# A change to a kernel

A Trainium2 kernel in raw Bass. Each change is traced through the code before it is run; then its result is given, and at the end why.

## The inputs

From the reference program:

~~~python
kernel_name = 'mk_macaron_d1_jaxref_r8_df53ac'
_drawn_inputs = setup_inputs
def setup_inputs(seed: int=0):
    np.random.seed(seed)
    _w = jnp.asarray
    def _L0_attn_setup():
        import jax, jax.numpy as jnp
        import numpy as np
        B, T, D, H = (64, 64, 128, 128)
        key = jax.random.key(seed)
        k1, k2, k3 = jax.random.split(key, 3)
        scale = 0.02
        return {'x': jax.random.normal(k1, (B, T, D), dtype=jnp.float32), 'Wi': jax.random.normal(k2, (H, D), dtype=jnp.float32) * scale, 'bi': jnp.zeros((H,), dtype=jnp.float32), 'Wh': jax.random.normal(k3, (H, H), dtype=jnp.float32) * scale, 'bh': jnp.zeros((H,), dtype=jnp.float32)}
    _L0_attn_in = _L0_attn_setup()
    def _L0_ffn_setup():
        import jax, jax.numpy as jnp
        import numpy as np
        B, T, D, E = (4, 128, 128, 8)
        HD = 4 * D
        key = jax.random.key(seed)
        k1, k2, k3, k4 = jax.random.split(key, 4)
        std = 0.5 * D ** (-0.5)
        bound = 3.0 ** 0.5 * std
        x = jax.random.normal(k1, (B, T, D), dtype=jnp.float32)
        router_w = jax.random.normal(k2, (E, D), dtype=jnp.float32) * 0.02
        expert_fc = jax.random.uniform(k3, (E, D, HD), dtype=jnp.float32, minval=-bound, maxval=bound)
        expert_proj = jax.random.normal(k4, (E, D, HD), dtype=jnp.float32) * 0.02
        return {'x': x, 'router_w': router_w, 'expert_fc': expert_fc, 'expert_proj': expert_proj}
    _L0_ffn_in = _L0_ffn_setup()
    _d = {'L0_attn_x': _L0_attn_in['x'], 'L0_attn_Wi': _L0_attn_in['Wi'], 'L0_attn_bi': _L0_attn_in['bi'], 'L0_attn_Wh': _L0_attn_in['Wh'], 'L0_attn_bh': _L0_attn_in['bh'], 'L0_ffn_router_w': _L0_ffn_in['router_w'], 'L0_ffn_expert_fc': _L0_ffn_in['expert_fc'], 'L0_ffn_expert_proj': _L0_ffn_in['expert_proj']}
    _x0 = _d['L0_attn_x']
    _d['L0_attn_x'] = jax.random.normal(jax.random.fold_in(jax.random.key(seed), 1), (16, 512, 128), dtype=_x0.dtype)
    del _x0
    return _d
def setup_inputs(seed=0):
    import zlib
    import numpy as np
    out = dict(_drawn_inputs(seed))
    spreads = {'L0_attn_bi': (0.0, 0.1), 'L0_attn_bh': (0.0, 0.1)}
    factors = {}
    for name, (base, spread) in spreads.items():
        noise = np.random.default_rng([zlib.crc32(name.encode()), seed]).standard_normal(out[name].shape)
        drawn = base * np.exp(spread * noise) if base else spread * noise
        out[name] = jnp.asarray(drawn.astype(out[name].dtype))
    for name, factor in factors.items():
        out[name] = (out[name] * factor).astype(out[name].dtype)
    return out
~~~

## The kernel

This version passes the check below. Parts that the changes do not touch are left out, as marked.

~~~python
from contextlib import ExitStack
import concourse.bass as bass
from concourse import mybir
F32 = mybir.dt.float32
BF16 = mybir.dt.bfloat16
I32 = mybir.dt.int32
U32 = mybir.dt.uint32
ALU = mybir.AluOpType
ACT = mybir.ActivationFunctionType
AX_X = mybir.AxisListType.X
P = 128
EPS = 1e-5
B, T, D, E, HD = 16, 512, 128, 8, 512
HC = HD // P
TH = P // B
UNIT = 32
UR = UNIT * B // P
NU = T // UNIT
NT = NU * UR
BEAT = 4
# ... lines 21 to 33 stand in the diff
NORMED = 2
# ... lines 35 to 51 stand in the diff
        self.index, self.second, self.u0, self.nu, self.grain = index, second, u0, nu, grain
        self.units = range(u0, u0 + nu)
        self.n0, self.J = u0 * UR, nu * UR
        self.S = self.J + E - 1
        self.V = nu // grain
# ... lines 57 to 62 stand in the diff
class Middle:
    def __init__(self, index, u0, nu):
        self.index, self.u0, self.nu = index, u0, nu
        self.units = range(u0, u0 + nu)
        self.n0, self.J = u0 * UR, nu * UR
# ... lines 68 to 75 stand in the diff
    u = hot_no(r, i) - HOTS
    q = r if u >= r.u0 else r.former
    return q, u - (q.u0 if q else 0)
def lay_out():
    routes, u = [], 0
    for nu, grain in zip(FIRST, GRAIN):
# ... lines 82 to 94 stand in the diff
        u += nu
# ... lines 96 to 102 stand in the diff
    middle_of = {u: m for m in middles for u in m.units}
    route_of = {u: r for r in first for u in r.units}
    element = lambda n: 0.15 + 0.00104 * n
    def dve_time(piece):
        what, key = piece[0], piece[1] if len(piece) > 1 else None
        if what in ("stats", "mstats"):
# ... lines 109 to 115 left out
        if what == "slots":
            small, large, rows = (element(n) + 0.034 for n in (key.V * E, key.V * E * E, key.J * E))
            scan = key.nu.bit_length() * (element(key.nu * E) + 0.034)
# ... lines 119 to 125 stand in the diff
            return 2 * element(key.S)
        if what == "place":
# ... lines 128 to 160 left out
        return out
    beats, pool_order, sp_items, order = [], [], [], []
# ... lines 163 to 169 stand in the diff
    ev.update({("in", u): at for u, at in enumerate(ARRIVE["rows"])})
    scattered, gathered = {}, {}
    tiles1 = [(r, k) for r in first for k in range(r.S)]
    at1 = at2 = 0
# ... lines 174 to 184 stand in the diff
        if not owner.second:
            return ahead_of(owner) * 2.0 - PR["lat1"] if owner.index else -900
        return ahead_of(owner) * PR["beat"] - PR["lat2"] - owner.J * (ROW + 0.6) - (PR["last"] if owner.last else 0)
    def urgency(job):
        what = job[1][0][0]
        if what == "centre":
            return -700
        if what in ("stats", "scale"):
# ... lines 193 to 199 left out
        what, key = p[1][:2]
# ... lines 201 to 214 left out
    def pool_until(limit):
        nonlocal pool_free
        while pool_wait:
# ... lines 218 to 230 left out
            else:
# ... lines 232 to 238 left out
                elif what == "fetch":
                    ev["load", key] = at + 0.1
                else:
# ... lines 242 to 248 stand in the diff
    def possible(piece):
        what, key = piece[0], piece[1] if len(piece) > 1 else None
# ... lines 251 to 272 left out
        if what == "turn":
            if lg_owner not in (None, key.index) or len(logits_of) >= 2 and logits_of[-2] not in ev:
# ... lines 275 to 281 stand in the diff
            former = key.former if not key.second else None if key.u0 else first[-1]
            if former and known("slots", former, 10) is None:
# ... lines 284 to 291 left out
        if what in ("eq", "hot"):
# ... lines 293 to 314 left out
    def candidate():
# ... lines 316 to 319 left out
        if at1 < len(tiles1):
            a = ev.get(("table", tiles1[at1][0]))
# ... lines 322 to 329 stand in the diff
    def matmuls(n, columns, need):
        nonlocal pe, clock, begun, busy, moved
        at = max(pe, need)
        for _ in range(n):
            while at >= begun + WINDOW:
                clock = 0.5 if moved < 12 and clock == 1.0 else 1.0 if busy > 0.95 * WINDOW else clock
                begun, busy, moved = begun + WINDOW, 0.0, 0.0
            d = max(SUB, columns * 2 / 2400) * (1 if clock == 1.0 else SLOW)
            busy, moved = busy + d, moved + columns / 128
# ... lines 339 to 341 left out
    def play(b, last, after):
# ... lines 343 to 346 left out
        def on_pe():
# ... lines 348 to 350 left out
            def turn(i):
                p = b.turns[i]
                k = turns_of.index(p)
# ... lines 354 to 364 stand in the diff
                    at = matmuls(2, 256, need[0])
                if half:
# ... lines 367 to 470 left out
        def on_dve():
# ... lines 472 to 491 left out
            for p in b.dve:
                what, key = p[0], p[1] if len(p) > 1 else None
                src = {"pick": lambda: ("logits", key, key.J // 4 - 1), "eq": lambda: ("index",) + hot_before(key, p[2]) if hot_no(key, p[2]) >= HOTS else None, "bias": lambda: ("xi", key), "add": lambda: ("gath", key),
# ... lines 495 to 505 left out
        while any(q[1] is not None for q in queue.values()):
# ... lines 507 to 514 left out
    behind = None
    while at1 < len(tiles1) or at2 < TILES2 or t < T or jobs or pool_wait or line or tile is not None or behind is not None:
        b = Beat(len(beats))
        b.tile, b.start = tile, pe
        while len(line) < DEPTH:
# ... lines 520 to 529 left out
            else:
                at1 += 1
                pool_wait.append((choice[1], ("fetch", g)))
        after = line.pop(0) if line and ev.get(("load", line[0]), 1e9) <= pe + PR["load"] else None
# ... lines 534 to 538 left out
        dve_at = max(dve, pe) + (0.2 * busy_tile * (n > 0) + 0.6 * busy_tile + 0.2 * (behind is not None))
        act_at = max(act, pe) + 0.1 * n + 0.66 * ((behind is not None) + (after is not None))
# ... lines 541 to 552 stand in the diff
                    break
                on_pe = what in TURNS or what in ("logits", "xi", "rank", "index")
# ... lines 555 to 586 left out
        b.early = b.tile is None and behind is None and after is None and not at1 and not b.turns and not b.pe
        play(b, behind, after)
        for what, c in roots:
            pool_wait.append((ev["mstats", c, c.J // 4 - 1], (what, c)))
        for p in b.dve:
            r = p[1] if len(p) > 1 else None
            if p[0] == "slots" and p[2] == 9:
# ... lines 594 to 601 stand in the diff
            if r is None:
                pool_wait.append((ev["y", g], ("put", g)))
# ... lines 604 to 622 left out
        behind, tile = b.tile, after
# ... lines 624 to 630 left out
def build(nc, x_rows, x_cols, w_in, fc_in, proj_in, out):
    routes, middles = lay_out()
    first = [r for r in routes if not r.second]
    second = [r for r in routes if r.second]
    beats, tiles, pool_order, sp_order = plan(routes, middles)[:4]
# ... lines 636 to 638 left out
    route_of = {u: r for r in first for u in r.units}
# ... lines 640 to 660 left out
    logits_no = numbered([p for p in pe_pieces if p[0] == "logits"], lambda p: (p[1].index, p[2]))
# ... lines 662 to 664 left out
    with ExitStack() as ctx:
        def sb(name, shape, dt=F32):
            return ctx.enter_context(nc.sbuf_tensor(name, shape, dt))
        def psum(name, shape=(P, 512)):
            return ctx.enter_context(nc.psum_tensor(name, list(shape), F32))
        def sem(name):
            return ctx.enter_context(nc.semaphore(name))
        ys1_dram = [nc.dram_tensor(f"ys1_dram{r.index}", [r.S * P, D], F32).ap() for r in first]
        xs2_dram = nc.dram_tensor("xs2_dram", [(DUMMY + 1) * P, W], F32).ap()
        pay = sb("pay", [P, NT, W])
        hsT = sb("hsT", [P, (T + 1) * B])
        xn1 = sb("xn1", [P, NORMED, UR, D])
        xnT = sb("xnT", [P, ZRING, 512])
        back = sb("back", [P, BACK, UR, D])
        fc_sb = sb("fc_sb", [P, E * HD])
        projT = sb("projT", [P, E * HC * D])
        w_all = sb("w_all", [P, 2 * P + E + 2])
# ... lines 682 to 685 left out
        ident = sb("ident", [P, P])
        level = sb("level", [P, P])
        before = sb("before", [P, P], BF16)
# ... lines 689 to 691 left out
        kio = sb("kio", [P, P])
# ... lines 693 to 712 left out
        xrt = sb("xrt", [P, 2, 512])
# ... lines 714 to 719 left out
        pos = sb("pos", [P, 2, NT], I32)
        count = sb("count", [P, 2, PAD + max(FIRST), E])
        cum_i = sb("cum_i", [P, VMAX, E], I32)
        begun = sb("begun", [P, VMAX + 1, E], I32)
# ... lines 724 to 739 left out
        past_i = sb("past_i", [P, 1], I32)
        eoff = sb("eoff", [P, len(first)], I32)
# ... lines 742 to 748 stand in the diff
        full = sb("full", [P, NS + 1, E], I32)
        listed = sb("listed", [P, NS + 1])
# ... lines 751 to 756 left out
        beyond = sb("beyond", [P, WIN, E])
# ... lines 758 to 764 stand in the diff
        r_sb = sb("r_sb", [P, 2, HD])
# ... lines 766 to 768 left out
        mT = psum("mT")
        hp = psum("hp", (P, 2, 512))
# ... lines 771 to 778 stand in the diff
        s_dve, s_pool, s_idle = sem("s_dve"), sem("s_pool"), sem("s_idle")
        s_tr, s_evac = sem("s_tr"), sem("s_evac")
        s_stats, s_scale, s_root, s_norm = sem("s_stats"), sem("s_scale"), sem("s_root"), sem("s_norm")
        s_logits, s_oh, s_rank, s_pos = sem("s_logits"), sem("s_oh"), sem("s_rank"), sem("s_pos")
# ... lines 783 to 789 stand in the diff
        s_store = [sem(f"s_store{i}") for i in range(RING)]
        s_put = [sem(f"s_put{i}") for i in range(RING)]
        s_tx, s_xt, s_wst, s_m1, s_relu = sem("s_tx"), sem("s_xt"), sem("s_wst"), sem("s_m1"), sem("s_relu")
        s_sq, s_m2, s_y = sem("s_sq"), sem("s_m2"), sem("s_y")
        s_xi, s_bias, s_mm, s_h = sem("s_xi"), sem("s_bias"), sem("s_mm"), sem("s_h")
# ... lines 795 to 800 left out
        def raw(u):
            return hsT[:, B + u * 512:B + (u + 1) * 512]
        def row_in(w, n):
# ... lines 804 to 809 stand in the diff
            return z[:, u % 2, j * P + th * B:j * P + (th + 1) * B]
# ... lines 811 to 813 left out
        def put_landed(engine, g):
# ... lines 815 to 831 stand in the diff
                if k == 0:
                    sp.wait_ge(s_dummy, 16)
                if k == 0 or stage_of(k - 1) != i:
# ... lines 835 to 842 stand in the diff
                    if is_second[g - RING]:
                        put_landed(sp, g - RING)
                    else:
                        sp.wait_ge(s_tx, g - RING + 1)
                sp.dma_start(xs_sb[:, g % RING, :], xs2_dram[bass.ds(at, P), :]).then_inc(s_load[g % RING], 16)
            def store(g):
# ... lines 849 to 861 stand in the diff
                    sp.dma_start(projT[:, :], proj_in).then_inc(s_pr, 16)
            for what in sp_order:
# ... lines 864 to 869 left out
                elif what[0] == "dummy":
# ... lines 871 to 880 stand in the diff
        def _(pool):
            pool.memset(ident[:, :], 0.0).then_inc(s_pool, 1)
            pool.wait_ge(s_pool, 1)
            pool.affine_select(out=ident[:, :], in_=ident[:, :], compare_op=ALU.not_equal, fill=1.0, base=0,
                               pattern=[[-1, P]], channel_multiplier=1).then_inc(s_const, 1)
            pool.memset(hsT[:, 0:B], 0.0).then_inc(s_const, 1)
            pool.memset(before[:, :], 1.0).then_inc(s_pool, 1)
            pool.memset(ones[:, :], 1.0).then_inc(s_const, 1)
            pool.iota(kio_i[:, :], pattern=[[1, P]], base=0, channel_multiplier=0).then_inc(s_const, 1)
            pool.iota(part_i[:, :], pattern=[[0, 1]], base=0, channel_multiplier=1).then_inc(s_const, 1)
            pool.iota(ids_i[:, :], pattern=[[1, NT]], base=0, channel_multiplier=NT).then_inc(s_const, 1)
            pool.iota(time_i[:, :, :], pattern=[[UNIT, NU], [1, UR]], base=0, channel_multiplier=0).then_inc(s_const, 1)
            pool.wait_ge(s_pool, 2)
            pool.affine_select(out=before[:, :], in_=before[:, :], compare_op=ALU.is_gt, fill=0.0, base=0,
                               pattern=[[1, P]], channel_multiplier=-1).then_inc(s_const, 1)
            pool.memset(begun[:, 0, :], 0).then_inc(s_const, 1)
# ... lines 897 to 903 stand in the diff
            pool.memset(blank[:, IDX:IDX + 1], 1.0).then_inc(s_blank, 1)
            pool.wait_ge(s_pool, 3)
            links = [3]
            landed, rests = {}, [0]
            def root(c):
                v = veps[:, c.n0:c.n0 + c.J]
                pool.wait_ge(s_stats, 4 * stats_no["mstats", c.index, c.J // 4 - 1])
                pool.tensor_scalar(v, mv[:, 2, c.n0:c.n0 + c.J, 1], EPS, None, ALU.add).then_inc(s_pool, 1)
                links[0] += 1
                pool.wait_ge(s_pool, links[0])
                pool.tensor_tensor(rstd[:, c.n0:c.n0 + c.J], v, half[:, 0:c.J], ALU.pow).then_inc(s_root, 1)
            def make_hot(r, i):
                u = hot_no(r, i)
                pool.wait_ge(s_slots, slots_no[r.index])
                if u >= HOTS:
# ... lines 919 to 925 stand in the diff
                                       ALU.is_equal, ALU.mult).then_inc(s_hot, 1)
            def fetch(g):
# ... lines 928 to 935 left out
                pool.indirect_dma_start(
                    out=xs_sb[:, g % RING, 0:D], out_offset=None, in_=x_rows.rearrange("p (n d) -> (p n) d", d=D),
                    in_offset=bass.IndirectOffsetOnAxis(ap=index[:, r.index, k:k + 1].bitcast(U32), axis=0)).then_inc(s_fetch[g % RING], 16)
# ... lines 939 to 947 left out
            def gather(r, u, j):
                k = r.tiles_before(u)
                if j == 0:
# ... lines 951 to 955 left out
                    if u >= BACK:
                        pool.wait_ge(s_add, 4 * add_no[u - BACK])
# ... lines 958 to 964 stand in the diff
                    out=out.rearrange("b t d -> (b t) d"), in_=y_sb[:, g % RING, :], in_offset=None,
                    out_offset=bass.IndirectOffsetOnAxis(ap=xs_sb[:, g % RING, IDX:IDX + 1].bitcast(U32), axis=0),
                    bounds_check=B * T - 1, oob_is_err=False).then_inc(s_put[g % RING], 16)
# ... lines 968 to 986 left out
        def _(dve):
            chain, pieces = [0], [0]
            def link(ins):
                chain[0] += 1
                ins.then_inc(s_dve, 1)
                dve.wait_ge(s_dve, chain[0])
            def statistics(what, c, i):
                if what == "mstats":
                    w = 2
                elif c.second:
                    w = 1
# ... lines 998 to 1004 stand in the diff
                    dve.bn_stats(stats[:, at, j, :], row_in(w, c.n0 + 4 * i + j)).then_inc(s_dve, 1)
                chain[0] += 4
                dve.wait_ge(s_dve, chain[0])
                for j in range(4):
                    dve.bn_aggr(mv[:, w, c.n0 + 4 * i + j, :], stats[:, at, j, :]).then_inc(s_stats, 1)
            def scale(r):
                J, n0 = r.J, r.n0
# ... lines 1012 to 1042 left out
            def slots(r, part):
                J, S, V, nu, n, n0 = r.J, r.S, r.V, r.nu, r.J // r.V, r.n0
# ... lines 1045 to 1047 left out
                rows = lambda a: a[:, 0:V, :].unsqueeze(2).to_broadcast([P, V, n, E])
# ... lines 1049 to 1090 left out
                elif part == 9:
                    n1 = n0 + J
# ... lines 1093 to 1105 left out
            def make_hot(r, i):
# ... lines 1107 to 1111 left out
                for q in range(UR):
                    n = u * UR + q
                    dve.tensor_scalar(hot[:, u % HOTS, q, :], kio[:, :], slot_f[:, n:n + 1], ids[:, n:n + 1],
                                      ALU.is_equal, ALU.mult).then_inc(s_hotd, 1)
# ... lines 1116 to 1121 left out
                                  tile_f[:, u * UR:(u + 1) * UR].unsqueeze(2).to_broadcast([P, UR, S]), ALU.is_equal).then_inc(s_eq, 1)
            def make_table(r):
# ... lines 1124 to 1130 stand in the diff
                link(dve.tensor_tensor(posw[:, 0:J, :], posw[:, 0:J, :], oh[:, 0:J, :], ALU.mult))
                link(dve.tensor_reduce(posf[:, 0:J], posw[:, 0:J, :], AX_X, ALU.add))
# ... lines 1133 to 1143 stand in the diff
                    link(dve.tensor_reduce(begin[:, :], tmp8[:, :, :], AX_X, ALU.add))
                    link(dve.tensor_tensor(end[:, :], begin[:, :], fresh[:, :], ALU.add))
# ... lines 1146 to 1172 left out
            def finish(g):
# ... lines 1174 to 1176 left out
                if is_second[g]:
                    dve.scalar_tensor_tensor(out=y_sb[:, g % RING, :], in0=yp[:, 0:D], scalar=xs_sb[:, g % RING, SCL:SCL + 1],
                                             in1=xs_sb[:, g % RING, XR:XR + D], op0=ALU.mult, op1=ALU.add).then_inc(s_y, 1)
                else:
# ... lines 1181 to 1187 stand in the diff
                    dve.scalar_tensor_tensor(out=pay[:, n, XR:XR + D], in0=back[:, u % BACK, q, :], scalar=scales[:, n:n + 1],
                                             in1=row_in(0, n), op0=ALU.mult, op1=ALU.add).then_inc(s_add, 1)
# ... lines 1190 to 1194 left out
            def add_states(r, i):
                dve.wait_ge(s_tr, turn_no["hadd", r, i])
                v = pay[:, r.n0 + 4 * i:r.n0 + 4 * i + 4, XR:XR + D]
                dve.tensor_tensor(v, v, mT[:, :].rearrange("p (j d) -> p j d", d=D), ALU.add).then_inc(s_evac, 1)
            dve.wait_ge(s_const, 1)
# ... lines 1200 to 1206 stand in the diff
                              kio[:, 0:E].unsqueeze(2).to_broadcast([P, E, E]), ALU.is_lt).then_inc(s_kc, 1)
            dve.tensor_copy(ids[:, :], ids_i[:, :]).then_inc(s_kc, 1)
# ... lines 1209 to 1223 stand in the diff
                    statistics(*piece)
                elif what == "scale":
# ... lines 1226 to 1262 left out
        def _(act):
# ... lines 1264 to 1302 left out
            def evacuate(what, *key):
                n = turn_no[(what, *key)]
                act.wait_ge(s_tr, n)
                if what == "turn":
                    m = xrt_order.index((key[0].index, key[1]))
                    if m >= 2:
                        act.wait_ge(s_logits, logits_no[xrt_order[m - 2]])
                    dst = xrt[:, m % 2, :]
                elif what == "turn2":
                    if key[0] >= ZRING:
                        act.wait_ge(s_xi, key[0] - ZRING + 1)
# ... lines 1314 to 1320 stand in the diff
                if b.steps:
                    for i in range(BEAT):
# ... lines 1323 to 1348 left out
        def _(pe):
# ... lines 1350 to 1356 left out
            def turn(piece):
# ... lines 1358 to 1363 left out
                elif what == "turn2":
                    m = next(m for m in middles if key in m.units)
                    pe.wait_ge(s_norm, 4 * norm_no[m.index, key - m.u0])
                    transpose4(n, [xn1[:, key % NORMED, q, :] for q in range(4)])
                elif what == "hadd":
                    u = key.u0 + piece[2]
                    pe.wait_ge(s_h, (u + 1) * UNIT)
# ... lines 1371 to 1379 stand in the diff
                    if half == 0:
                        k = lg_order.index(r.index)
                        if i == 0 and k:
# ... lines 1383 to 1392 stand in the diff
            def rank(r):
                J, dst, n = r.J, bank(r), r.J * E
# ... lines 1395 to 1469 left out
            def step(t):
                if t % UNIT == 0:
                    pe.wait_ge(s_bias, t // UNIT + 1)
                if t:
# ... lines 1474 to 1481 stand in the diff
                else:
                    inputs(piece[1], half)
            pe.wait_ge(s_const, 2)
            pe.wait_ge(s_w, 16)
# ... lines 1486 to 1493 stand in the diff
                n = len(b.steps)
                products = [p for p in b.pe if p[0] in ("logits", "xi")]
# ... lines 1496 to 1526 left out
                for p in products:
                    split(p, 1)
# ... lines 1529 to 1535 stand in the diff
                    if p[0] == "rank":
# ... lines 1537 to 1542 left out
def _laid_out(x, Wi, bi, Wh, bh, router_w, expert_fc, expert_proj):
    import numpy as _np
    rows = x.reshape(B, NU, TH, UR, D).transpose(2, 0, 1, 3, 4).reshape(P, NT, D)
    cols = rows.transpose(2, 1, 0).reshape(D, NT * P)
    small = _np.concatenate([Wi.T, Wh.T, router_w.T, bi[:, None], bh[:, None]], axis=1)
    fc = expert_fc.transpose(1, 0, 2).reshape(D, E * HD)
    proj = expert_proj.reshape(E, D, HC, P).transpose(3, 0, 2, 1).reshape(P, E * HC * D)
    return {"x_rows": rows.reshape(P, NT * D), "x_cols": cols, "w_in": small, "fc_in": fc, "proj_in": proj}
def kernel(**inputs):
# ... lines 1552 to 1557 left out
    for name, a in _laid_out(*[_np.asarray(inputs[name]) for name in _INS]).items():
        a = _np.ascontiguousarray(a)
        arrays[f"in_{name}_dram"] = a
        args.append(nc.dram_tensor(f"in_{name}_dram", a.shape, _mybir.dt.from_np(a.dtype), kind="ExternalInput").ap())
    for i, (shape, dtype) in enumerate(_OUTS):
        dt = _mybir.dt.from_np(_np.dtype(dtype))
        args.append(nc.dram_tensor(f"out_{i}_dram", shape, dt, kind="ExternalOutput").ap())
# ... lines 1565 to 1567 left out
~~~

## The check

Each version is built for the chip and then run in the instruction-level simulator with its race detector on. The run must end, and the outputs must be finite and agree with the reference within bounds. A version can fail by a data race, a semaphore race, a deadlock, NaN or inf, wrong values, a read of memory that it has not written, or a refusal by the build. The simulator fills memory that was never written with NaN and refuses most reads of bytes that still belong to an earlier tile.

## Change 1, to the kernel above

~~~diff
--- before.py
+++ after.py
@@ -21,13 +21,14 @@
 FIRST = [4, 12]
 GRAIN = [1, 2]
 MIDDLE = [1] * 16
-SECOND = [8, 1, 1, 3, 2, 1]
+SECOND = [2, 2, 1, 3, 3, 1, 2, 1, 1]
 PAD = 8
 W = D + 3
 XR, IDX, EXP, SCL = 0, D, D + 1, D + 2
+POOLS = [15, 1]
+TILES2 = sum(UR * nu + E - 1 for nu in POOLS)
 REACH = NT * P + P
-DUMMY = E * REACH // P
-TILES2 = NT + E - 1
+DUMMY = len(POOLS) * E * REACH // P
 RING = 16
 ZRING = 4
 BACK = 3
@@ -35,17 +36,18 @@
 FILL = 256
 DEPTH = 4
 HOTS = 6
-IDLE = 16
+IDLE = 2
 REST = 0
 JMAX = UR * max(FIRST + SECOND)
 VMAX = max(n // g for n, g in zip(FIRST, GRAIN))
 SMAX = JMAX + E - 1
 FCS = 4
-COLS = 4
-FIRST_IN = [("cols", 0), ("fc", 0), ("fc", 1), ("fc", 2), ("fc", 3), ("cols", 1), ("proj",), ("cols", 2), ("cols", 3)]
-ARRIVE = {"cols": [6.5, 19.8, 33.0, 37.5], "fc": [8.7, 10.9, 13.1, 15.3], "proj": 28.5,
-          "rows": [39.0 + 1.4 * u for u in range(4)] + [50.0 + 2.5 * u for u in range(12)]}
-PR = {"lat1": 257.014, "lat2": 6.888, "lat3": 280.818, "last": 39.822, "hor": 22.162, "beat": 4.785, "put": 8.213, "dve": 3.168, "act": 0.985, "pe": 2.73, "early": 1.56, "load": 0.762, "hold": -180.402, "late": -51.474, "gather": -36.832, "scatter2": 97.23, "fetch": -64.725, "slack": -73.151}
+COLS = [[u] for u in range(FIRST[0])] + [list(range(u, min(u + 4, NU))) for u in range(FIRST[0], NU, 4)]
+LATER = range(FIRST[0], len(COLS))
+FIRST_IN = [("cols", i) for i in range(FIRST[0])] + [("landed",)] + [("fc", i) for i in range(FCS)] + [("proj",)] + [("cols", i) for i in LATER]
+ARRIVE = {"cols": [3.4 + 0.8 * i for i in range(FIRST[0])] + [23.0 + 3.2 * i for i in range(len(LATER))],
+          "fc": [10.0, 11.5, 13.0, 14.0], "proj": 20.0, "rows": [34.0 + 1.2 * u for u in range(FIRST[0])] + [45.0 + 2.0 * u for u in range(NU - FIRST[0])]}
+PR = {"lat1": 95.0, "lat2": 26.246, "lat3": 14.676, "last": -58.888, "hor": 122.796, "beat": 3.1, "put": 46.447, "dve": 2.11, "act": 0.464, "pe": 2.404, "early": 0.447, "load": 1.264, "hold": 6.94, "late": 11.096, "gather": 59.474, "scatter2": 102.401, "fetch": 10.0, "slack": 0.0}
 TURNS = ("turn", "turn2", "hadd", "centre")
 class Route:
     def __init__(self, index, second, u0, nu, grain=1):
@@ -57,6 +59,7 @@
         self.lo = self.hi = 0
         self.former = None
         self.last = second and u0 + nu == NU
+        self.pool, self.opens, self.closes, self.avail = 0, False, False, 0
     def tiles_before(self, u):
         v = (u - self.u0) // self.grain + 1
         return min(UR * self.grain * v + E - 1, self.S)
@@ -68,8 +71,10 @@
 class Beat:
     def __init__(self, at):
         self.at, self.tile, self.steps, self.turns, self.pe, self.dve, self.early = at, None, [], [], [], [], False
+def piece_of(u):
+    return next(i for i, units in enumerate(COLS) if u in units)
 def hot_by_dve(r, i):
-    return r.index == 0 and i % 2 == 0
+    return i % 4 != 3 if r.index == 0 else i % 2 == 0
 def hot_no(r, i):
     return r.u0 + i
 def hot_before(r, i):
@@ -82,13 +87,19 @@
         routes.append(Route(len(routes), False, u, nu, grain))
         routes[-1].former = routes[-2] if u else None
         u += nu
-    u = 0
-    for nu in SECOND:
-        r = Route(len(routes), True, u, nu)
-        r.lo = max(r.n0 - (E - 1), 0)
-        r.hi = TILES2 if r.last else r.n0 + r.J
-        u += nu
-        routes.append(r)
+    u = tiles = 0
+    for pool, units in enumerate(POOLS):
+        u1, row = u, u * UR
+        while u < u1 + units:
+            r = Route(len(routes), True, u, SECOND[len(routes) - len(FIRST)])
+            u += r.nu
+            r.pool, r.opens, r.closes = pool, r.u0 == u1, u == u1 + units
+            r.lo = tiles + max(r.n0 - row - (E - 1), 0)
+            r.hi = tiles + r.n0 - row + r.J + (E - 1 if r.closes else 0)
+            r.avail = r.hi if r.closes else r.hi - (E - 1)
+            routes.append(r)
+        assert u == u1 + units
+        tiles = r.hi
     middles, u = [], 0
     for nu in MIDDLE:
         middles.append(Middle(len(middles), u, nu))
@@ -96,7 +107,7 @@
     return routes, middles
 def plan(routes, middles):
     SUB, SIG, WIDE, SLOW = 0.1115, 0.327, 0.09, 1.9
-    ROW, LAND, WINDOW, HOT = 1.27 + REST / 900, 2.2, 3.413, 1.5
+    ROW, LAND, WINDOW, HOT = 1.26 + REST / 900, 2.2, 3.413, 3.4
     first = [r for r in routes if not r.second]
     second = [r for r in routes if r.second]
     last_stage = dict(zip(second[1:], second))
@@ -119,7 +130,7 @@
             return [scan, 4 * small, large, large + 2 * small, max(key.V - 1, 1) * small, 3 * small, 2 * rows, 2 * rows, 2 * rows,
                     rows + 4 * element(key.J) + 0.1, 2 * small + 0.2][piece[2]]
         if what == "hot":
-            return 1.45
+            return 1.2
         if what == "eq":
             return element(UR * key.S)
         if what == "table":
@@ -163,7 +174,7 @@
     pool_wait, pool_free = [], 6.0
     jobs = [[None, [("centre", i) for i in range(E)]]] + [[r, work(r)] for r in first for work in (deciding, scaling)]
     jobs += [[m, middle(m)] for m in middles]
-    pe, dve, act, t = 8.0, 6.0, 6.0, 0
+    pe, dve, act, t = 4.2, 5.5, 3.0, 0
     ev = {("proj",): ARRIVE["proj"]}
     ev.update({("cols", i): at for i, at in enumerate(ARRIVE["cols"])})
     ev.update({("fc", i): at for i, at in enumerate(ARRIVE["fc"])})
@@ -174,11 +185,11 @@
     line = []
     lg_owner, lg_last, lg_after, given = None, None, {}, set()
     turns_of, logits_of, est, held = [], [], {}, []
-    clock, begun, busy, moved = 1.0, 5.0, 3.0, 25.0
+    clock, begun, busy, moved = 1.0, 3.1, 1.1, 8.0
     def ahead_of(r):
         if not r.second:
             return sum(q.S for q in first[:r.index]) - at1
-        return len(tiles1) - at1 + max(last_stage[r].hi - (E - 1) - at2 if r.u0 else 0, 0)
+        return len(tiles1) - at1 + max(last_stage[r].avail - at2 if r.u0 else 0, 0)
     def spare(owner):
         if isinstance(owner, Middle):
             return (owner.u0 * UNIT - t) * 0.66 - PR["lat3"] if owner.u0 else -850
@@ -242,7 +253,7 @@
                     ev["free", key] = at
     def ready(r):
         rows = scattered.get(r.index, [])
-        if len(rows) < r.J + int(r.last):
+        if len(rows) < r.J + int(r.closes):
             return None
         known = ev.get(("list", r, 1))
         return None if known is None else max(rows + [known])
@@ -275,7 +286,7 @@
                 return None
             return ev.get(("hadd", key, piece[2]))
         if what == "logits":
-            return ev.get(("turn", key, piece[2]) if key.second else ("cols", (key.u0 + piece[2]) // COLS))
+            return ev.get(("turn", key, piece[2]) if key.second else ("cols", piece_of(key.u0 + piece[2])))
         if what == "pick":
             if piece[2]:
                 return known("pick", key, piece[2] - 1)
@@ -322,8 +333,8 @@
             if a is not None:
                 return tiles1[at1], max(a, free)
         if at2 < TILES2:
-            a = ready(next(r for r in second if r.last or at2 < r.hi - (E - 1)))
-            ahead = max([r.hi - (E - 1) for r in second if ready(r) is not None and not r.last], default=0) - at2
+            a = ready(next(r for r in second if at2 < r.avail))
+            ahead = max([r.avail for r in second if ready(r) is not None], default=0) - at2
             if a is not None and (t >= T or ahead > PR["hold"]):
                 return (None, at2), max(a, free, pe)
         return None
@@ -354,11 +365,11 @@
                 what, key = p[0], p[1]
                 src = {"turn": lambda: ("hadd", key, p[2]), "turn2": lambda: ("mnorm", middle_of[key], key - middle_of[key].u0),
                        "hadd": lambda: ("h", (key.u0 + p[2] + 1) * UNIT - 1), "centre": lambda: ("fc", key * FCS // E)}[what]()
-                yield src, turns_of[k - 1] if k else None
+                yield src, turns_of[k - 3 if what == "centre" else k - 1] if k >= (3 if what == "centre" else 1) else None
                 ev["tr", p] = matmuls(2, 512, need[0]) if what == "centre" else matmuls(4, 128, need[0])
             def split(p, half):
                 if p[0] == "logits":
-                    yield ("turn", p[1], p[2]) if p[1].second else ("cols", (p[1].u0 + p[2]) // COLS), lg_after.get(p[1].index)
+                    yield ("turn", p[1], p[2]) if p[1].second else ("cols", piece_of(p[1].u0 + p[2])), lg_after.get(p[1].index)
                     at = matmuls(4, 8, need[0])
                 else:
                     yield ("turn2", p[1]), ("h", UNIT * (p[1] - 1) - 1) if p[1] >= 2 else None
@@ -541,12 +552,15 @@
         until = max(pe_at, pe + 0.6 * n)
         dve_room, act_room, pe_room = until + PR["dve"], until + PR["act"], pe_at + PR["pe"]
         est, roots = {}, []
+        quiet = b.tile is None and behind is None and after is None and not n and not at1
         for job in sorted(jobs, key=urgency):
             while job[1] and not (busy_tile and n and urgency(job) > PR["hor"]):
                 piece = job[1][0]
                 what = piece[0]
                 at = possible(piece)
                 if at is None or what in TURNS and len(b.turns) == 2:
+                    break
+                if quiet and what in TURNS + ("logits", "rank", "index") and (b.turns or b.pe or at > pe + 0.2):
                     break
                 if what == "mroot":
                     roots.append(job[1].pop(0))
@@ -594,8 +608,8 @@
                 held += [(ev[p], "hot", r, i) for i in range(r.J // 4) if not hot_by_dve(r, i)]
             elif p[0] in ("place", "scale") and r.second and ("place", r) in ev and ("scale", r) in ev:
                 pool_wait.extend((max(ev["place", r], ev["scale", r]), ("scatter", r, j)) for j in range(r.J))
-            elif p[0] == "list" and p[2] == 0 and r.last:
-                sp_items.append((ev[p] - 1.0, ("close",)))
+            elif p[0] == "list" and p[2] == 0 and r.closes:
+                sp_items.append((ev[p] - 1.0, ("close", r.pool)))
                 scattered.setdefault(r.index, []).append(ev[p] + 9.0)
         if behind is not None:
             g, (r, k) = behind, order[behind]
@@ -742,7 +756,7 @@
         hot = sb("hot", [P, HOTS, UR, P])
         eqt = sb("eqt", [P, HOTS, UR, SMAX])
         index = sb("index", [P, len(first), SMAX], I32)
-        NS = len(second)
+        NS = len(second) + len(POOLS) - 1
         tmp8 = sb("tmp8", [P, E, E])
         total = sb("total", [P, NS + 1, E])
         rounded = sb("rounded", [P, E], I32)
@@ -758,7 +772,7 @@
         found = sb("found", [P, WIN])
         list_f = sb("list_f", [P, TILES2])
         list_i = sb("list_i", [P, TILES2], I32)
-        rest_i = sb("rest_i", [P, E], I32)
+        rest_i = sb("rest_i", [P, len(POOLS), E], I32)
         xs_sb = sb("xs_sb", [P, RING, W])
         xT_sb = sb("xT_sb", [P, 2, P])
         w_sb = sb("w_sb", [P, 2, HD])
@@ -771,8 +785,8 @@
         xTp, yp, lg = psum("xTp"), psum("yp"), psum("lg")
         s_w, s_pr = sem("s_w"), sem("s_pr")
         s_fc = [sem(f"s_fc{i}") for i in range(FCS)]
-        s_cols = [sem(f"s_cols{i}") for i in range(NU // COLS)]
-        s_in = [sem(f"s_in{u}") for u in range(NU)]
+        s_cols = [sem(f"s_cols{i}") for i in range(len(COLS))]
+        s_in = [sem(f"s_in{u}") for u in range(NU // 2)]
         s_const, s_blank, s_kc = sem("s_const"), sem("s_blank"), sem("s_kc")
         s_level, s_rwp, s_rw = sem("s_level"), sem("s_rwp"), sem("s_rw")
         s_dummy, s_rest, s_close = sem("s_dummy"), sem("s_rest"), sem("s_close")
@@ -783,7 +797,7 @@
         s_slots, s_hot, s_hotd, s_eq = sem("s_slots"), sem("s_hot"), sem("s_hotd"), sem("s_eq")
         s_index, s_table, s_eoff, s_list = sem("s_index"), sem("s_table"), sem("s_eoff"), sem("s_list")
         s_scat = [sem(f"s_scat{r.index}") for r in second]
-        s_gath = [sem(f"s_gath{u}") for u in range(NU)]
+        s_gath = [sem(f"s_gath{u}") for u in range(BACK)]
         s_add = sem("s_add")
         s_load = [sem(f"s_load{i}") for i in range(RING)]
         s_fetch = [sem(f"s_fetch{i}") for i in range(RING)]
@@ -804,6 +818,8 @@
             return raw(n // UR)[:, n % UR * D:(n % UR + 1) * D] if w == 0 else pay[:, n, XR:XR + D]
         def bank(r):
             return lg[:, :] if r.second else z[:, r.index, :]
+        def centre_bank(e):
+            return (mT[:, :], hp[:, 0, :], hp[:, 1, :])[e % 3]
         def z_step(t):
             u, s = divmod(t, UNIT)
             th, j = divmod(s, UR)
@@ -815,17 +831,20 @@
             n = sum(is_second[i] == is_second[g] for i in range(g % RING, g + 1, RING))
             engine.wait_ge((s_put if is_second[g] else s_store)[g % RING], 16 * n)
         def stage_of(n):
-            return next(i for i, r in enumerate(second) if r.last or n < r.hi - (E - 1))
+            return next(i for i, r in enumerate(second) if n < r.avail)
         @block.sync
         def _(sp):
             def cols_in(i):
-                n0, n1 = i * COLS * UR, (i + 1) * COLS * UR
-                sp.dma_start(pay[:, n0:n1, 0:D], x_cols[:, n0 * P:n1 * P].rearrange("d (n p) -> d n p", p=P)).then_inc(s_cols[i], 16)
+                u0, u1 = COLS[i][0], COLS[i][-1] + 1
+                dst = xnT[:, u0, :] if i < FIRST[0] else hsT[:, B + u0 * 512:B + u1 * 512]
+                sp.dma_start(dst, x_cols[:, u0 * 512:u1 * 512]).then_inc(s_cols[i], 16)
             def fc_part(i):
                 w = E * HD // FCS
                 sp.dma_start(fc_sb[:, i * w:(i + 1) * w], fc_in[:, i * w:(i + 1) * w]).then_inc(s_fc[i], 16)
             def rows_in(u):
-                sp.dma_start(raw(u), x_rows[:, u * 512:(u + 1) * 512]).then_inc(s_in[u], 16)
+                if u >= FIRST[0]:
+                    sp.wait_ge(s_logits, logits_no[route_of[u].index, u - route_of[u].u0])
+                sp.dma_start(raw(u), x_rows[:, u * 512:(u + 1) * 512]).then_inc(s_in[u // 2], 16)
             def load(g):
                 _, k = tiles[g]
                 i = stage_of(k)
@@ -835,8 +854,8 @@
                     sp.wait_ge(s_list, i + 1)
                     for q in range(i + 1):
                         sp.wait_ge(s_scat[q], 16 * second[q].J)
-                    if second[i].last:
-                        sp.wait_ge(s_close, 16 * E)
+                    if second[i].closes:
+                        sp.wait_ge(s_close, 16 * E * (second[i].pool + 1))
                 at = nc.values_load(list_i[0:1, k:k + 1], engines=[mybir.EngineType.SP], min_val=0, max_val=DUMMY * P,
                                     skip_runtime_bounds_check_because="made from counts of tokens")
                 if g >= RING:
@@ -849,13 +868,15 @@
                 r, k = tiles[g]
                 sp.wait_ge(s_y, g + 1)
                 sp.dma_start(ys1_dram[r.index][k * P:(k + 1) * P, :], y_sb[:, g % RING, :]).then_inc(s_store[g % RING], 16)
-            def close(e):
-                at = nc.values_load(rest_i[0:1, e:e + 1], engines=[mybir.EngineType.SP], min_val=0, max_val=DUMMY * P - P,
+            def close(q, e):
+                at = nc.values_load(rest_i[0:1, q, e:e + 1], engines=[mybir.EngineType.SP], min_val=0, max_val=DUMMY * P - P,
                                     skip_runtime_bounds_check_because="made from counts of tokens")
                 sp.dma_start(xs2_dram[bass.ds(at, P), :], blank[:, :]).then_inc(s_close, 16)
             for what in FIRST_IN:
                 if what[0] == "cols":
                     cols_in(what[1])
+                elif what[0] == "landed":
+                    sp.wait_ge(s_cols[FIRST[0] - 1], 16)
                 elif what[0] == "fc":
                     fc_part(what[1])
                 else:
@@ -871,10 +892,10 @@
                     sp.wait_ge(s_blank, 2)
                     sp.dma_start(xs2_dram[DUMMY * P:(DUMMY + 1) * P, :], blank[:, :]).then_inc(s_dummy, 16)
                 elif what[0] == "close":
-                    sp.wait_ge(s_rest, 1)
+                    sp.wait_ge(s_rest, what[1] + 1)
                     for e in range(E):
-                        close(e)
-            sp.wait_ge(s_close, 16 * E)
+                        close(what[1], e)
+            sp.wait_ge(s_close, 16 * E * len(POOLS))
             for g in range(NG - RING, NG):
                 put_landed(sp, g)
         @block.gpsimd
@@ -897,7 +918,9 @@
             pool.memset(open1[:, 0, :], 0.0).then_inc(s_const, 1)
             pool.memset(count[:, :, 0:PAD, :], 0.0).then_inc(s_const, 1)
             pool.memset(list_f[:, :], float(DUMMY)).then_inc(s_const, 1)
-            pool.memset(listed[:, 0:1], 0.0).then_inc(s_const, 1)
+            for r in second:
+                if r.opens:
+                    pool.memset(listed[:, second.index(r) + r.pool:second.index(r) + r.pool + 1], float(r.lo)).then_inc(s_const, 1)
             pool.memset(half[:, :], -0.5).then_inc(s_pool, 1)
             pool.memset(blank[:, :], 0.0).then_inc(s_blank, 1)
             pool.wait_ge(s_blank, 1)
@@ -919,7 +942,7 @@
                     q, k = hot_before(r, i)
                     pool.wait_ge(s_index, index_no[q.index, k])
                 if u == 0 or r.index and i == 0:
-                    pool.wait_ge(s_kc, 9)
+                    pool.wait_ge(s_kc, 7 + 2 * len(POOLS))
                 for q in range(UR):
                     n = u * UR + q
                     pool.tensor_scalar(hot[:, u % HOTS, q, :], kio[:, :], slot_f[:, n:n + 1], ids[:, n:n + 1],
@@ -958,7 +981,7 @@
                 n = u * UR + j
                 pool.indirect_dma_start(
                     out=back[:, u % BACK, j, :], out_offset=None, in_=ys1_dram[r.index][0:k * P, :],
-                    in_offset=bass.IndirectOffsetOnAxis(ap=pos[:, 0, n:n + 1].bitcast(U32), axis=0)).then_inc(s_gath[u], 16)
+                    in_offset=bass.IndirectOffsetOnAxis(ap=pos[:, 0, n:n + 1].bitcast(U32), axis=0)).then_inc(s_gath[u % BACK], 16)
             def put(g):
                 pool.wait_ge(s_y, g + 1)
                 pool.indirect_dma_start(
@@ -998,7 +1021,7 @@
                     dve.wait_ge(s_evac, turn_no["hadd", c, i])
                 else:
                     w = 0
-                    dve.wait_ge(s_in[c.u0 + i], 16)
+                    dve.wait_ge(s_in[(c.u0 + i) // 2], 32)
                 at = pieces[0] % 2
                 pieces[0] += 1
                 for j in range(4):
@@ -1124,7 +1147,7 @@
                 dve.wait_ge(s_index, index_no[r.index, r.J // UR - 1])
                 dve.tensor_scalar(index[:, r.index, 0:r.S], bank(r)[:, 0:r.S], 0.0, None, ALU.add).then_inc(s_table, 1)
             def place(r):
-                J, s = r.J, second.index(r)
+                J, s = r.J, second.index(r) + r.pool
                 rk3 = lg[:, 0:(J + 1) * E].rearrange("p (j e) -> p j e", e=E)
                 dve.wait_ge(s_rank, rank_no[r.index])
                 link(dve.tensor_tensor(posw[:, 0:J, :], rk3[:, 0:J, :], total[:, s, :].unsqueeze(1).to_broadcast([P, J, E]), ALU.add))
@@ -1133,11 +1156,11 @@
                 link(dve.tensor_tensor(total[:, s + 1, :], rk3[:, J, :], total[:, s, :], ALU.add))
                 dve.tensor_scalar(pos[:, 1, r.n0:r.n0 + J], posf[:, 0:J], float(DUMMY * P - 1), None, ALU.min).then_inc(s_pos, 1)
             def enter(r, part):
-                s, n = second.index(r), r.hi - r.lo
+                s, n = second.index(r) + r.pool, r.hi - r.lo
                 if part == 0:
-                    if r.last:
-                        dve.tensor_scalar(rest_i[:, :], total[:, s + 1, :], 0.0, None, ALU.add).then_inc(s_rest, 1)
-                    link(dve.tensor_scalar(rounded[:, :], total[:, s + 1, :], float(P - 1 if r.last else 0), None, ALU.add))
+                    if r.closes:
+                        dve.tensor_scalar(rest_i[:, r.pool, :], total[:, s + 1, :], 0.0, None, ALU.add).then_inc(s_rest, 1)
+                    link(dve.tensor_scalar(rounded[:, :], total[:, s + 1, :], float(P - 1 if r.closes else 0), None, ALU.add))
                     link(dve.tensor_scalar(full[:, s + 1, :], rounded[:, :], 7, None, ALU.arith_shift_right))
                     link(dve.tensor_tensor(fresh[:, :], full[:, s + 1, :], full[:, s, :], ALU.subtract))
                     link(dve.tensor_tensor(tmp8[:, :, :], lower[:, :, :], fresh[:, :].unsqueeze(1).to_broadcast([P, E, E]), ALU.mult))
@@ -1181,7 +1204,7 @@
                     dve.tensor_copy(y_sb[:, g % RING, :], yp[:, 0:D]).then_inc(s_y, 1)
             def add_back(u):
                 r = route_of[u]
-                dve.wait_ge(s_gath[u], 16 * UR)
+                dve.wait_ge(s_gath[u % BACK], 16 * UR * (u // BACK + 1))
                 dve.wait_ge(s_scale, scale_no[r.index])
                 for q in range(UR):
                     n = u * UR + q
@@ -1200,7 +1223,7 @@
             dve.tensor_scalar(level[:, :], ident[:, :], -1.0 / D, None, ALU.add).then_inc(s_level, 1)
             dve.wait_ge(s_rwp, 1)
             dve.tensor_copy(rwc[:, :], yp[:, 0:E]).then_inc(s_rw, 1)
-            dve.wait_ge(s_const, 13)
+            dve.wait_ge(s_const, 12 + len(POOLS))
             link(dve.tensor_copy(kio[:, :], kio_i[:, :]))
             dve.tensor_scalar(pref[:, :], kio[:, 0:E], -1.0, float(E), ALU.mult, ALU.add).then_inc(s_kc, 1)
             dve.tensor_tensor(lower[:, :, :], kio[:, 0:E].unsqueeze(1).to_broadcast([P, E, E]),
@@ -1209,15 +1232,18 @@
             dve.tensor_copy(lane[:, :], part_i[:, :]).then_inc(s_kc, 1)
             dve.tensor_tensor(bias[:, :], bi, bh, ALU.add).then_inc(s_kc, 1)
             dve.tensor_scalar(kiod[:, :], kio[:, 0:TILES2 + 1], float(-DUMMY), None, ALU.add).then_inc(s_kc, 1)
-            dve.tensor_scalar(total[:, 0, :], kio[:, 0:E], float(REACH), None, ALU.mult).then_inc(s_kc, 1)
-            dve.tensor_scalar(full[:, 0, :], kio[:, 0:E], float(REACH // P), None, ALU.mult).then_inc(s_kc, 1)
+            for r in second:
+                if r.opens:
+                    s, q = second.index(r) + r.pool, r.pool * E
+                    dve.tensor_scalar(total[:, s, :], kio[:, 0:E], float(q), float(REACH), ALU.add, ALU.mult).then_inc(s_kc, 1)
+                    dve.tensor_scalar(full[:, s, :], kio[:, 0:E], float(q), float(REACH // P), ALU.add, ALU.mult).then_inc(s_kc, 1)
             link(dve.tensor_scalar(high_i[:, :], part_i[:, :], 4, None, ALU.arith_shift_right))
             link(dve.tensor_scalar(high[:, :], high_i[:, :], float(UR - B * T), None, ALU.mult))
             link(dve.scalar_tensor_tensor(out=row0[:, :], in0=part_i[:, :], scalar=float(T), in1=high[:, :],
                                           op0=ALU.mult, op1=ALU.add))
             dve.tensor_scalar(pay[:, :, IDX:IDX + 1].bitcast(I32), time_i[:, :, :].rearrange("p u j -> p (u j)").unsqueeze(2),
                               row0[:, 0:1], None, ALU.add).then_inc(s_kc, 1)
-            dve.wait_ge(s_kc, 9)
+            dve.wait_ge(s_kc, 7 + 2 * len(POOLS))
             def side(piece):
                 what = piece[0]
                 if what in ("stats", "mstats"):
@@ -1314,7 +1340,7 @@
                     dst = xnT[:, key[0] % ZRING, :]
                 else:
                     dst = fc_sb[:, key[0] * HD:(key[0] + 1) * HD]
-                act.activation(dst, mT[:, :], ACT.Copy).then_inc(s_evac, 1)
+                act.activation(dst, centre_bank(key[0]) if what == "centre" else mT[:, :], ACT.Copy).then_inc(s_evac, 1)
             for b in beats:
                 after, last = tile_at(b.at + 1), tile_at(b.at - 1)
                 turns = [p if p[0] != "hadd" else None for p in b.turns] + [None, None]
@@ -1371,9 +1397,9 @@
                     transpose4(n, [hsT[:, B + u * 512 + q * P:B + u * 512 + (q + 1) * P] for q in range(4)])
                 else:
                     pe.wait_ge(s_fc[key * FCS // E], 16)
-                    if n > 1:
-                        pe.wait_ge(s_evac, n - 1)
-                    pe.matmul(mT[:, :], level[:, :], fc_sb[:, key * HD:(key + 1) * HD], start=True, stop=True).then_inc(s_tr, 1)
+                    if n > 3:
+                        pe.wait_ge(s_evac, n - 3)
+                    pe.matmul(centre_bank(key), level[:, :], fc_sb[:, key * HD:(key + 1) * HD], start=True, stop=True).then_inc(s_tr, 1)
             def logits(r, i, half):
                 if r.second:
                     m = xrt_order.index((r.index, i))
@@ -1383,10 +1409,11 @@
                             pe.wait_ge(s_pos, pos_no[lg_order[k - 1]])
                         pe.wait_ge(s_evac, turn_no["turn", r, i])
                 elif half == 0:
-                    pe.wait_ge(s_cols[(r.u0 + i) // COLS], 16)
+                    pe.wait_ge(s_cols[piece_of(r.u0 + i)], 16)
                 for q in (2 * half, 2 * half + 1):
                     j = 4 * i + q
-                    cols = xrt[:, m % 2, q * P:(q + 1) * P] if r.second else pay[:, r.n0 + j, 0:D]
+                    src = xrt[:, m % 2, :] if r.second else xnT[:, i, :] if r.index == 0 else raw(r.u0 + i)
+                    cols = src[:, q * P:(q + 1) * P]
                     mm = pe.matmul(bank(r)[:, j * E:(j + 1) * E], cols, rwc[:, :], start=True, stop=True)
                 if half:
                     mm.then_inc(s_logits, 1)
@@ -1474,8 +1501,8 @@
                     pe.wait_ge(s_h, t)
                 pe.matmul(z_step(t), WhT, state(t - 1) if t else hsT[:, 0:B], start=False, stop=True,
                           skip_group_check=True).then_inc(s_mm, 1)
-            def keep_warm():
-                pe.matmul(hp[:, 0, 0:FILL], ident[:, :], w_all[:, 0:FILL], start=True, stop=True)
+            def keep_warm(early=False):
+                pe.matmul(lg[:, 0:FILL] if early else hp[:, 0, 0:FILL], ident[:, :], w_all[:, 0:FILL], start=True, stop=True)
             def split(piece, half):
                 if piece[0] == "logits":
                     logits(piece[1], piece[2], half)
@@ -1486,8 +1513,8 @@
             pe.wait_ge(s_level, 1)
             pe.matmul(yp[:, 0:E], level[:, :], rwT, start=True, stop=True).then_inc(s_rwp, 1)
             for _ in range(IDLE):
-                keep_warm()
-            pe.wait_ge(s_const, 13)
+                keep_warm(True)
+            pe.wait_ge(s_const, 12 + len(POOLS))
             pe.wait_ge(s_rw, 1)
             for b in beats:
                 now, after, last = b.tile, tile_at(b.at + 1), tile_at(b.at - 1)
@@ -1529,7 +1556,7 @@
                 if alone and n > 3 and not products:
                     keep_warm()
                 if b.early:
-                    keep_warm()
+                    keep_warm(True)
                 if after is not None:
                     load_offset(after)
                 for p in b.pe:
~~~

### Trace

1. Hunks in order:
- Constants: SECOND has nine entries, POOLS=[15,1], TILES2, DUMMY, IDLE, COLS, FIRST_IN, ARRIVE, PR.
- Route and layout: `pool/opens/closes/avail`, `lo`, `hi`; `hot_by_dve` widened.
- Plan: timing figures, `avail` in place of `hi-(E-1)`, a `quiet` break, centre look-back of 3, `close` carries a pool.
- Allocation: NS=10, `rest_i` [P,2,E]; `s_cols` 7, `s_in` 8, `s_gath` 3.
- SP: `cols_in` writes `xnT` or `hsT`, `rows_in` waits on `s_logits`, loads and closes per pool.
- Pool: `listed` memsets, `s_kc` count, `s_gath[u % BACK]`.
- DVE: paired `s_in` wait, index shifted by `r.pool`, bases per pool, new counts.
- ACT/PE: centre rotates over mT, hp0, hp1; logits read `xnT` or `raw`; early warm-up goes to `lg`.

2. Counts. TILES2 = (60+7)+(4+7) = 78; REACH = 8320 = 65·128; DUMMY = 2·8·65 = 1040. `kio[:, 0:TILES2 + 1]` is 79 of 128 columns. SECOND sums to 16, and its first eight entries (2,2,1,3,3,1,2,1) sum to 15, so the assertion holds for both pools. JMAX is still 48.

3. `s_const`: ident, hsT, ones, kio_i, part_i, ids_i, time_i, before, begun, open1, count and list_f make 12. The loop over `r.opens` adds two, each with `then_inc(s_const, 1)`. Total 14 = `12 + len(POOLS)`. `s_kc`: pref, lower, ids, lane, bias, kiod give 6, two per pool give 4, the IDX write gives 1. That is 11 = `7 + 2 * len(POOLS)`. Both waits are reachable.

4. Does each pool use its own chain? `s = second.index(r) + r.pool`: pool 0 has s=0..7 and writes up to 8; pool 1 has s=9 and writes 10. With NS=10, `total`, `full` and `listed` have 11 entries. Starts at 0 and 9 are written by the setup loops. `(kio + q) * REACH` gives pool 1, e=7 the base 15·8320 = 124800. `listed` at 9 starts at `r.lo` = 67, which is pool 0's `hi`. Pool 0 can need at most 60+7 tiles, so its list cannot reach entry 67. Pool 1 occupies 67..77.

5. Do closing rows stay in bounds? At most 8192 real rows plus 128 blank rows fit REACH per expert. The largest `rest_i` is about 125312, below `DUMMY * P - P` = 132992. WIN is defined in a line left out; the widest window shrinks from 32 to 19, and the closing window is 49..67, that is 18.

6. `s_close`: could the wait for 128 be met by pool 1's closes? `sp.wait_ge(s_close, 16 * E * (second[i].pool + 1))` runs on SP at load k=49, the first of stage 7 (`avail` of stage 6 is 56-7=49). SP issues in order, so if load 49 stands before `("close", 1)`, only pool 0's 128 can exist at that wait. If load 49 stood after it, sixteen DMAs would feed a wait for 128. The order comes from `sp_items` times. Pool 1's list needs unit 15, after step 511. Unit 14's list comes about 32 steps (some 21 us) earlier, and `ahead` = 67 - at2 then exceeds hold 6.94, so choices run on, four deep. Load 49 then comes roughly ten microseconds before close 1. This is an estimate and remains the thinnest point; nothing in the printed waits enforces it.

7. Deadlock on `s_rest`? DVE increments in route order: 1 for pool 0, 2 for pool 1; SP waits for `what[1] + 1`. The load of a closing stage follows its close through `ready`, which needs J+1 entries, the extra one at list + 9.0. It closes.

8. Columns. `xnT[:, u0, :]` receives 512 columns, u0=0..3 of ZRING=4. `x_cols[:, u0 * 512:u1 * 512]` is unit u's four 128-column blocks; logits slice `q * P`, so the data match. PE waits on `s_cols[piece_of(...)]`: u=0→0, u=4→4, u=15→6.

9. Does ACT overwrite `xnT` too early in turn2 for units 0..3, which has no `s_xi` wait? It waits on `s_tr` from a transpose that PE issues after `s_norm`, long after route 0's logits on PE; the Trainium skill states under TensorE that matmuls start and complete in program order. Ordered.

10. For u≥4 columns and rows share `raw(u)`. `rows_in` waits on `s_logits` for that very unit, whose matmuls waited for the column DMA, so both the WAW and the WAR are ordered. Can SP stall for ever? PE's route-1 logits need only `s_cols`, issued earlier in FIRST_IN. A cycle would need those logits planned behind work that needs a later SP DMA, such as tile 16, whose `y_sb` slot reuse needs an SP store. Columns arrive at 23..29 in the plan and route 1's spare is about 23·2-95 = -49, so they are planned early; the placing lines are left out.

11. `s_in[u // 2]`: pairs (0,1)…(14,15) lie within one route; the wait is 32, the total ever posted. The Trainium skill's DMA page warns that intermediate values of a shared semaphore say nothing about which bytes landed; here only the full total is awaited. Fine.

12. `s_gath[u % BACK]`: u=0 waits 64; u=3 gathers only after `s_add` of u=0, and DVE raises that after its wait. u=15 waits 64·6=384, with generations 0,3,…,15 on semaphore 0. No two generations overlap.

13. Centre. Evacuation numbers 1..8 belong to e=0..7. e=3 (n=4, mT) waits for 1; e=4 (n=5, hp0) for 2; e=7 (n=8, hp0) for 5, which is e=4. Each wait frees exactly the reused bank. Bank conflict with warm-up? The early forms go to `lg`, whose first real writer is a second-route logits. The remaining `keep_warm()` calls need recurrence steps in their beat (the printed one n>3). The first tile's use of hp needs centred weights, hence all eight evacuations; the weight-copy lines are left out.

14. Hot pieces: route 1's even i move to DVE, so Pool's `r.index and i == 0` wait on `s_kc` no longer runs. Is kio/ids still ordered? Pool waits on `s_slots`, raised by DVE after its own `wait_ge(s_kc, 11)`. That closes it. DVE's own wait for reuse of a hot slot at u≥HOTS lies in left-out lines.

15. `pay[:, n, 0:D]` no longer receives columns; `add_back` writes XR before statistics, scale and scatter. No printed reader precedes it. Semaphores: -42+27, so fewer; SBUF growth is a few hundred bytes, less WIN's shrinkage.

16. Weighing: every printed count and index agrees. The riskiest new access is the `rows_in` overwrite of `raw(u)`, closed by the `s_logits` wait. The residual doubts are the plan order behind `s_close` (C) and SP stalls (D). The forecast is a pass.

Verdict before the run: it passes the check (chance of passing: 70 in 100).

### Result

The version passed the check.

## Why change 1 passed

A near version failed with a data race:

~~~text
PsumBankConflict: PSUM bank conflict (core 0): DVE READ(xTp) and the earlier PE WRITE(xTp) both use PSUM bank 5, partitions 0-31, and nothing orders them: the earlier instruction is PE instruction #438 and engine DVE is only synchronized with PE instructions through #433.
Prior Instruction I-10562 :  PE Matmult out=[dt.float32@xTp_set+256:[[512, 128], [1, 256]]] in=[dt.float32@w_all_set:[[266, 128], [1, 256]], dt.float32@ident_set:[[128, 128], [1, 128]]] start_tensor_calc=True stop_tensor_calc=True tile_size=(128, 128) tile_position=(0, 0) 
[cut]
~~~

From that version to this one:

~~~diff
--- before.py
+++ after.py
@@ -1502,6 +1502,6 @@
                 pe.matmul(z_step(t), WhT, state(t - 1) if t else hsT[:, 0:B], start=False, stop=True,
                           skip_group_check=True).then_inc(s_mm, 1)
-            def keep_warm():
-                pe.matmul(xTp[:, 256:256 + FILL], ident[:, :], w_all[:, 0:FILL], start=True, stop=True)
+            def keep_warm(early=False):
+                pe.matmul(lg[:, 0:FILL] if early else hp[:, 0, 0:FILL], ident[:, :], w_all[:, 0:FILL], start=True, stop=True)
             def split(piece, half):
                 if piece[0] == "logits":
@@ -1514,5 +1514,5 @@
             pe.matmul(yp[:, 0:E], level[:, :], rwT, start=True, stop=True).then_inc(s_rwp, 1)
             for _ in range(IDLE):
-                keep_warm()
+                keep_warm(True)
             pe.wait_ge(s_const, 12 + len(POOLS))
             pe.wait_ge(s_rw, 1)
@@ -1557,5 +1557,5 @@
                     keep_warm()
                 if b.early:
-                    keep_warm()
+                    keep_warm(True)
                 if after is not None:
                     load_offset(after)
~~~

Warm-up matmuls most easily break this version. They carry no `then_inc`, so no other engine can wait for one. Their bank must therefore have no reader or writer on another engine that could run beside them, except one ordered by a PE wait before them (for an earlier access) or by a later PE increment (for a later one).

The near version sent every warm-up to `xTp[:, 256:256 + FILL]`. Its message names the pair: a PE write of `xTp` at +256 (#438) and a later DVE read of `xTp`, with DVE synchronized with PE only through #433. Which of the `keep_warm` calls #438 was is not shown.

Writing only the upper 256 columns does not help. The message counts by bank and partitions, and the Trainium skill's PSUM page says the same: disjoint columns of one bank and quadrant still collide on the chip.

Here `lg[:, 0:FILL] if early else hp[:, 0, 0:FILL]` keeps warm-ups off `xTp`. In the early beats `hp` would be unsafe, because `centre_bank` puts centring there and ACT may still be reading it when a warm-up runs; the `IDLE` calls stand before all centring. `bank(r)` gives `lg` only to second routes, so `lg` has no printed reader that early; later readers wait on later PE increments, and matmuls complete in program order. The non-early call keeps `hp`, as in the passing kernel. Its readers there, and the definition of `alone`, are left out, so its safety is likely and rests on the simulator's pass.

The trace in hindsight. Step 13 decided it: it asked "Bank conflict with warm-up?" and closed the early calls by the move to `lg`. It also recounted the centring waits rightly: n = 4 waits for 1, and n = 8 waits for 5, which is e = 4 on the same bank. The final weighing ranked another access as riskiest, while the near version failed on the warm-up bank.

Step 13's non-early `hp` call and first-tile claim rested on left-out lines. Step 10's planning and step 14's slot reuse did too, and step 6 on a time estimate. The pass settles these doubts for this planned order in the simulator only; chip behaviour was not run.

To carry over. When filler matmuls without a semaphore increment are moved, or their bank gains a new user, check by whole PSUM bank and partitions, not by columns, who on another engine reads or writes that bank, and which PE wait before the filler (for an earlier access) or later PE increment (for a later one) orders that access.
